# A change to a kernel

A Trainium2 kernel in raw Bass. Each change is traced through the code before it is run; then its result is given, and at the end why.

## The inputs

From the reference program:

~~~python
kernel_name = 'mk_seq_preln_d2_jaxref_r8_b31a83'
~~~

The reference program's inputs, by name, type and shape:

~~~text
L0_attn_x: float32 [16, 256, 128]
L0_attn_Wqkv: float32 [128, 384]
L0_attn_bqkv: float32 [384]
L0_attn_Wout: float32 [128, 128]
L0_attn_bout: float32 [128]
L0_ffn_wf: float32 [128, 128]
L0_ffn_uf: float32 [128, 128]
L0_ffn_bf: float32 [128]
L0_ffn_wi: float32 [128, 128]
L0_ffn_ui: float32 [128, 128]
L0_ffn_bi: float32 [128]
L0_ffn_wc: float32 [128, 128]
L0_ffn_uc: float32 [128, 128]
L0_ffn_bc: float32 [128]
L0_ffn_wo: float32 [128, 128]
L0_ffn_uo: float32 [128, 128]
L0_ffn_bo: float32 [128]
L0_ffn_in_c: float32 [128]
L1_attn_w_qkv: float32 [384, 128]
L1_attn_w_out: float32 [128, 128]
L1_ffn_Wr: float32 [128, 16]
L1_ffn_br: float32 [16]
L1_ffn_W1: float32 [16, 128, 256]
L1_ffn_b1: float32 [16, 256]
L1_ffn_W2: float32 [16, 256, 128]
L1_ffn_b2: float32 [16, 128]
~~~

## The kernel

This version passes the check below. Parts that the changes do not touch are left out, as marked.

~~~python
from contextlib import ExitStack
import concourse.bass as bass
from concourse import mybir
F32 = mybir.dt.float32
BF16 = mybir.dt.bfloat16
I32 = mybir.dt.int32
U32 = mybir.dt.uint32
ALU = mybir.AluOpType
ACT = mybir.ActivationFunctionType
AX = mybir.AxisListType
P = 128
B = 16
S = 256
D = 128
H = 16
HD = D // H
# ... lines 17 to 19 left out
RING = 3
PARTS = 3
PAIRS = 6 * HD
SCALE = HD ** -0.5
# ... lines 24 to 27 left out
class Signal:
    def __init__(self, nc, ctx, name, per=1):
        self.sem = ctx.enter_context(nc.semaphore(name))
        self.per = per
    def at(self, b, part=None):
        value = b * self.per + (self.per if part is None else part)
        assert not isinstance(value, int) or value > 0
        return value
    def due(self, b, part=None):
        value = b * self.per + (self.per if part is None else part)
        return not isinstance(value, int) or value > 0
def steady(eng, t):
    eng.nop(nofuse=True)
def newton_steps(t, pool, root, mark, b):
    y, u, v = root[:, 0, :], root[:, 1, :], root[:, 3, :]
    j = 0
    for _ in range(NEWTON):
        if j:
            pool.wait_ge(mark.sem, mark.at(b, j))
        pool.tensor_tensor(u, y, y, ALU.mult).then_inc(mark.sem, 1)
        pool.wait_ge(mark.sem, mark.at(b, j + 1))
        pool.tensor_tensor(u, u, v, ALU.mult).then_inc(mark.sem, 1)
        pool.wait_ge(mark.sem, mark.at(b, j + 2))
        steady(pool, t)
        pool.tensor_scalar(u, u, -0.5, 1.5, ALU.mult, ALU.add).then_inc(mark.sem, 1)
# ... lines 53 to 58 stand in the diff
    def sig(name, per=1):
        return Signal(nc, ctx, name, per)
    with ExitStack() as scope:
        def psum(name, cols=512):
            return scope.enter_context(nc.psum_tensor(name, [P, cols], F32))
        def tmp(name, shape, dt=F32):
            return scope.enter_context(nc.sbuf_tensor(name, shape, dt))
        X, XN2T, state = t["X"], t["XN2T"], t["state"]
        ident, ident16 = t["ident"], t["ident16"]
        Wqkv, Wout = tmp("Wqkv", [P, 3 * D]), tmp("Wout", [P, D])
        bqk, bqk_s = tmp("bqk", [P, 2]), tmp("bqk_s", [P, 2])
        bv, bo = tmp("bv", [P, D]), tmp("bo", [P, D])
        gates_w, gates_u, gates_uh = tmp("gates_w", [P, 3, D]), tmp("gates_u", [P, 3, D]), tmp("gates_uh", [P, 3, D])
        gates_b, gates_bh = tmp("gates_b", [P, 3]), tmp("gates_bh", [P, 3])
        c_start, zeros = tmp("c_start", [P, 1]), tmp("zeros", [P, S])
# ... lines 74 to 82 left out
        KS = [tmp(f"KS_{r}", [PAIRS + PARTS, H, S], BF16) for r in range(RING)]
        V = [tmp(f"V_{r}", [P, TT, H, 32]) for r in range(RING)]
        negmax = tmp("negmax", [P, TT, H])
        maxrest = tmp("maxrest", [P, TT, H])
        maxpart = tmp("maxpart", [P, TT, PARTS, H], BF16)
        maxT = tmp("maxT", [PARTS * H, S], BF16)
        probs = [tmp(f"probs_{r}", [P, 4, S]) for r in range(2)]
        OT = [tmp(f"OT_{r}", [P, NG, S]) for r in range(RING)]
        rz = tmp("rz", [P, TT, H])
        on = tmp("on", [P, TT, D])
# ... lines 93 to 100 left out
        p_out = psum("p_out")
        p_misc = psum("p_misc")
        scratch = [nc.dram_tensor(f"scratch_{r}", [2, PARTS, HD, H, S], BF16).ap() for r in range(RING)]
# ... lines 104 to 110 stand in the diff
        norm_a = sig("norm_a", 2)
        xnT_p = sig("xnT_p")
        xnT_s = sig("xnT_s")
# ... lines 114 to 153 left out
        def pipeline(eng, iteration):
            for n in range(-1, PEEL):
                iteration(n, n % RING)
            with eng.Fori(0, (B - 1 - PEEL) // RING, 1) as k:
                for c in range(RING):
                    iteration(k * RING + (PEEL + c), (PEEL + c) % RING)
            for n in range(B - 1, LAST):
                iteration(n, n % RING)
        def active(n, lag):
            return not isinstance(n, int) or 0 <= n - lag < B
        def at(n, first):
            return isinstance(n, int) and n == first
        block = scope.enter_context(nc.Block())
        @block.sync
        def _(sp):
            xv = t["x_dram"].rearrange("(n p) d -> p n d", p=P)
            sp.dma_start(X[:, 0:2, :], xv[:, 0:2, :]).then_inc(x_in[0].sem, 16)
            sp.dma_start(Wqkv[:, :], t["Wqkv"]).then_inc(w_in.sem, 16)
            sp.dma_start(bqk[:, :], t["bqk"]).then_inc(w_in.sem, 16)
# ... lines 173 to 187 stand in the diff
                    if stack_in.due(b - 1):
                        sp.wait_ge(stack_in.sem, stack_in.at(b - 1))
                    for i in range(PARTS):
                        if i == 0:
                            sp.wait_ge(qk_s.sem, qk_s.at(b))
                        else:
                            sp.wait_ge(split.sem, split.at(b, 1 + i))
                        for j in range(2):
# ... lines 196 to 201 stand in the diff
                    for i in range(PARTS):
                        k = PARTS - i
                        src = scratch[r][0, i].rearrange("(o d) h t -> o d (h t)", o=1)
                        sp.dma_start(QS[r][first:first + k * HD, :, :], src.broadcast_to([k, HD, H * S])).then_inc(stack_in.sem, 16)
                        sp.dma_start(KS[r][first:first + k * HD, :, :], scratch[r][1, 0:k].rearrange("k d h t -> (k d) (h t)"))\
                            .then_inc(stack_in.sem, 16)
                        first += k * HD
                if active(n, 1):
# ... lines 210 to 212 left out
                    for i in range(PARTS):
                        sp.dma_start(QS[q][PAIRS + i:PAIRS + i + 1, :, :], maxT[i * H:(i + 1) * H, :])\
                            .then_inc(maxrow_in.sem, 16)
                    sp.wait_ge(maxrow_in.sem, maxrow_in.at(b))
                    steady(sp, t)
# ... lines 218 to 235 stand in the diff
                        pool.wait_ge(parts_out.sem, parts_out.at(n - 1))
                    pool.tensor_tensor(part[:, 2, :, :], rest[:, :, :], part[:, 1, :, :], ALU.subtract).then_inc(split.sem, 1)
                if active(n, -1):
                    pool.wait_ge(seed_a.sem, seed_a.at(n + 1))
                    newton(root1[(r + 1) % RING], newton_a, n + 1)
                if active(n, 2):
                    b, q = n - 2, (r - 2) % RING
                    if x1_s.due(b - RING):
                        pool.wait_ge(x1_s.sem, x1_s.at(b - RING))
                    steady(pool, t)
                    pool.tensor_tensor(xb[q][:, :, :], X[:, bass.ds(2 * b, 2), :],
                                       bo[:, :].rearrange("p (o d) -> p o d", o=1).broadcast_to([P, TT, D]), ALU.add)\
                        .then_inc(xb_s.sem, 1)
                if active(n, 3):
                    b, q = n - 3, (r - 3) % RING
                    pool.wait_ge(seed_b.sem, seed_b.at(b))
                    newton(root2[q], newton_b, b)
            pipeline(pool, iteration)
        @block.vector
        def _(dve):
# ... lines 256 to 258 left out
            for r in range(RING):
                dve.memset(V[r][:, :, :, HD:HD + 1], 1.0).then_inc(t["v_set"].sem, 1)
            dve.wait_ge(t["v_set"].sem, 6)
            def layer_stats(b, stats, mv, root, st, sd, prev_norm):
                steady(dve, t)
                for i in range(TT):
                    dve.bn_stats(stats[:, i, :], X[:, 2 * b + i, :]).then_inc(st.sem, 1)
# ... lines 266 to 272 left out
                dve.tensor_scalar(root[:, 3, :], mv[:, :, 1], EPS, None, ALU.add).then_inc(sd.sem, 1)
# ... lines 274 to 284 left out
            def row_max(b, u):
# ... lines 286 to 290 left out
                dve.tensor_reduce(negmax[:, i, 2 * hp:2 * hp + 2], p_max[u % 2][:, :].rearrange("p (h k) -> p h k", h=2),
                                  AX.X, ALU.max, negate=True).then_inc(max_s.sem, 1)
# ... lines 293 to 301 left out
                dve.tensor_copy(hs[1], maxrest[:, :, :]).then_inc(msplit.sem, 1)
                dve.wait_ge(msplit.sem, msplit.at(b, 3))
                dve.tensor_tensor(hs[2], maxrest[:, :, :], hs[1], ALU.subtract).then_inc(msplit.sem, 2)
# ... lines 305 to 311 stand in the diff
                dve.scalar_tensor_tensor(out=cb[:, :], in0=gate[:, 1, :], scalar=1.0, in1=gate[:, 2, :], op0=ALU.add, op1=ALU.mult)\
                    .then_inc(cell.sem, 1)
                dve.wait_ge(cell.sem, cell.at(b, 2))
                dve.scalar_tensor_tensor(out=state[:, :], in0=ca[:, :], scalar=0.5, in1=cb[:, :], op0=ALU.mult, op1=ALU.add)\
                    .then_inc(cell.sem, 1)
            def quotient(b, i):
# ... lines 318 to 321 left out
                dve.reciprocal(rz[:, i, :], heads[:, :, HD]).then_inc(rz_s.sem, 1)
                dve.wait_ge(rz_s.sem, rz_s.at(b, i + 1))
                dve.tensor_tensor(on[:, i, :].rearrange("p (h d) -> p h d", d=HD), heads[:, :, 0:HD],
                                  rz[:, i, :].rearrange("p (h o) -> p h o", o=1).broadcast_to([P, H, HD]), ALU.mult)\
                    .then_inc(on_s.sem, 1)
            def iteration(n, r):
# ... lines 328 to 333 stand in the diff
                        units = [lambda u=u: row_max(n, u) for u in MAX_BEFORE]
                    units += [lambda: None] * (3 - len(units))
                    units[0]()
                    if s == 2 and active(n, 0):
# ... lines 338 to 340 left out
                        dve.tensor_tensor(V[r][:, :, :, 0:HD], p_misc[:, 0:S].rearrange("p (i h d) -> p i h d", i=TT, d=HD),
                                          bv[:, :].rearrange("p (o h d) -> p o h d", o=1, d=HD).broadcast_to([P, TT, H, HD]), ALU.add)\
# ... lines 343 to 386 left out
        @block.scalar
        def _(act):
            def iteration(n, r):
                for s in range(8):
# ... lines 391 to 395 left out
                    if s == 1 and active(n, 0):
                        act.wait_ge(qk_p.sem, qk_p.at(n))
                        if parts_out.due(n - 1):
                            act.wait_ge(parts_out.sem, parts_out.at(n - 1))
# ... lines 400 to 406 stand in the diff
                                               bias=(bqk_s if j == 0 else bqk)[:, j:j + 1], scale=sc).then_inc(qk_s.sem, 1)
                    if s == 4 and active(n, 3):
# ... lines 409 to 420 left out
                    if s == 6 and active(n, 1):
# ... lines 422 to 425 left out
                        act.activation(maxT[:, :], p_misc[0:PARTS * H, 0:S // 2].bitcast(BF16), ACT.Copy).then_inc(maxT_s.sem, 1)
# ... lines 427 to 446 left out
                    if s == 7 and active(n, 4):
                        b = n - 4
                        act.wait_ge(gc_p.sem, gc_p.at(b))
                        act.activation(gate[:, 2, :], p_misc[:, 0:S], ACT.Tanh, bias=gates_b[:, 2:3]).then_inc(gc_s.sem, 1)
# ... lines 451 to 458 left out
        def _(pe):
# ... lines 460 to 494 left out
            def misc(n, r, at_slot):
# ... lines 496 to 563 left out
                if at_slot == "6b" and active(n, 4):
# ... lines 565 to 570 left out
                    for j in range(2):
                        pe.matmul(p_misc[:, j * S:(j + 1) * S], gates_w[:, j, :], xn2T[:, :], start=True, stop=False)
                        mm = pe.matmul(p_misc[:, j * S:(j + 1) * S], gates_uh[:, j, :], state[:, :], start=False, stop=True)
                    mm.then_inc(gfi_p.sem, 1)
                if at_slot == "7b" and active(n, 4):
                    pe.wait_ge(gfi_s.sem, gfi_s.at(b4))
                    pe.matmul(p_misc[:, 0:S], gates_w[:, 2, :], xn2T[:, :], start=True, stop=False)
                    pe.matmul(p_misc[:, 0:S], gates_uh[:, 2, :], state[:, :], start=False, stop=True).then_inc(gc_p.sem, 1)
            def iteration(n, r):
                q1, q2 = (r - 1) % RING, (r - 2) % RING
# ... lines 581 to 587 stand in the diff
                    if s == 7 and active(n, 0):
                        pe.wait_ge(stack_in.sem, stack_in.at(n))
                        units = [lambda u=u: maxima(n, r, u) for u in MAX_BEFORE]
# ... lines 591 to 606 left out
E = 16
HID = 256
TOP = 2
TOKENS = B * S
REGION = TOKENS + P
TILES = 80
ROW = D + 2
# ... lines 614 to 616 left out
def linear_attention_and_routing(nc, ctx, t):
    def sig(name, per=1):
        return Signal(nc, ctx, name, per)
    with ExitStack() as scope:
        def psum(name, cols=512):
            return scope.enter_context(nc.psum_tensor(name, [P, cols], F32))
        def tmp(name, shape, dt=F32):
            return scope.enter_context(nc.sbuf_tensor(name, shape, dt))
        X, XN2T, state, ident = t["X"], t["XN2T"], t["state"], t["ident"]
        w = t["w2"]
        count = t["count"]
# ... lines 628 to 671 left out
        LAST, PEEL = B + 5, 7
        def active(n, lag):
            return not isinstance(n, int) or 0 <= n - lag < B
        def at(n, first):
            return isinstance(n, int) and n == first
        def pipeline(eng, iteration):
            for n in range(PEEL):
                iteration(n, n % PAIR)
            with eng.Fori(0, (B - 1 - PEEL) // PAIR, 1) as k:
                for c in range(PAIR):
                    iteration(k * PAIR + (PEEL + c), (PEEL + c) % PAIR)
# ... lines 683 to 688 stand in the diff
            pool.tensor_scalar(uoh[:, :], w["uo"][:, :], 0.5, None, ALU.mult).then_inc(s2.sem, 1)
            for r in range(PAIR):
                pool.memset(KVones[r][:, :, D:D + H], 1.0).then_inc(s2.sem, 1)
            for r in range(PAIR):
                pool.iota(pay[r][:, :, :, D + 1], pattern=[[1, TOP], [2 * P, TT]], base=r * TOP * S, channel_multiplier=2,
                          allow_small_or_imprecise_dtypes=True).then_inc(s2.sem, 1)
            def iteration(n, r):
                o = 1 - r
                if active(n, 5):
                    b = n - 5
                    pool.wait_ge(pos_s.sem, pos_s.at(b))
                    if ids_up.due(b - PAIR, 1):
                        pool.wait_ge(ids_up.sem, ids_up.at(b - PAIR))
                    pool.wait_ge(gate_in.sem, gate_in.at(b))
                    pool.wait_ge(nm4.sem, nm4.at(b))
                    if sent.due(b - 1):
                        pool.wait_ge(sent.sem, sent.at(b - 1))
                    steady(pool, t)
                    for i in range(TT):
                        for k in range(TOP):
                            pool.indirect_dma_start(out=disp, out_offset=bass.IndirectOffsetOnAxis(ap=pos[o][:, i, k:k + 1], axis=0),
                                                    in_=pay[o][:, k, i, :], in_offset=None).then_inc(sent.sem, 16)
                if active(n, 4) and not (isinstance(n, int) and n - 4 < PAIR):
                    b = n - 4
                    pool.wait_ge(sent.sem, sent.at(b - PAIR))
                    steady(pool, t)
                    pool.tensor_scalar(pay[r][:, :, :, D + 1], pay[r][:, :, :, D + 1], float(PAIR * TOP * S), None, ALU.add)\
                        .then_inc(ids_up.sem, 1)
                if active(n, 4):
                    b = n - 4
                    pool.wait_ge(nm4.sem, nm4.at(b))
                    steady(pool, t)
                    pool.tensor_tensor(X[:, bass.ds(2 * b, 2), :], X[:, bass.ds(2 * b, 2), :], pay[r][:, 0, :, 0:D], ALU.add)\
                        .then_inc(res.sem, 1)
                if active(n, 1):
                    b = n - 1
                    pool.wait_ge(t_s.sem, t_s.at(b))
                    if el_s.due(b - PAIR):
                        pool.wait_ge(el_s.sem, el_s.at(b - PAIR))
                    pool.tensor_tensor(rot[o][:, :, :], t1[:, :, :], t2[:, :, :], ALU.add).then_inc(rot_s.sem, 1)
            pipeline(pool, iteration)
        @block.vector
        def _(dve):
            def root_step(m, r, step):
# ... lines 733 to 736 left out
                if step == 0:
# ... lines 738 to 745 left out
                    dve.tensor_scalar(v, mv[r][:, :, 1], EPS, None, ALU.add).then_inc(sd.sem, 1)
# ... lines 747 to 749 left out
                elif step == 2:
                    dve.wait_ge(sd.sem, sd.at(m, 2))
                    dve.tensor_scalar(y.bitcast(I32), u.bitcast(I32), -1.0, float(MAGIC), ALU.mult, ALU.add).then_inc(sd.sem, 1)
                elif newton < 3 * NEWTON:
# ... lines 754 to 757 left out
                    if newton % 3 == 0:
                        dve.tensor_tensor(u, y, y, ALU.mult).then_inc(nw.sem, 1)
                    elif newton % 3 == 1:
                        dve.scalar_tensor_tensor(out=u, in0=u, scalar=-0.5, in1=v, op0=ALU.mult, op1=ALU.mult).then_inc(nw.sem, 1)
                    else:
                        dve.scalar_tensor_tensor(out=y, in0=u, scalar=1.5, in1=y, op0=ALU.add, op1=ALU.mult).then_inc(nw.sem, 1)
                else:
                    dve.wait_ge(nw.sem, nw.at(m, 3 * NEWTON))
                    dve.scalar_tensor_tensor(out=shift, in0=mv[r][:, :, 0], scalar=-1.0, in1=y, op0=ALU.mult, op1=ALU.mult).then_inc(nw.sem, 1)
            def wide(ap, shape):
                return ap.broadcast_to(shape)
            def iteration(n, r):
# ... lines 770 to 777 left out
                if active(n, 0):
# ... lines 779 to 781 left out
                    dve.tensor_tensor(zs[r][:, :], p_h[:, 0:S], UC[:, :], ALU.add).then_inc(z_s.sem, 1)
                if active(n, 5):
# ... lines 784 to 786 left out
                    if at(n, 5):
                        dve.wait_ge(t["count_set"].sem, 2)
# ... lines 789 to 791 left out
                    dve.tensor_tensor(nxt[:, :], p_r[:, 96:96 + E], cur[:, :], ALU.add).then_inc(pos_s.sem, 1)
                if active(n, 5):
                    b = n - 5
                    dve.wait_ge(pos_s.sem, pos_s.at(b, 2))
                    dve.tensor_tensor(mine[:, :, :, :], hot[o][:, :, :, :],
                                      wide(place[:, :, :].rearrange("p i (o e) -> p i o e", o=1), [P, TT, TOP, E]), ALU.mult).then_inc(pos_s.sem, 1)
                if active(n, 5):
                    b = n - 5
                    dve.wait_ge(pos_s.sem, pos_s.at(b, 3))
                    dve.tensor_reduce(posf[:, :, :], mine[:, :, :, :], AX.X, ALU.add).then_inc(pos_s.sem, 1)
# ... lines 802 to 815 left out
                if active(n, 0):
                    dve.wait_ge(x2_s.sem, x2_s.at(n))
                    steady(dve, t)
                    for i in range(TT):
                        dve.bn_stats(stats3[r][:, i, :], X[:, 2 * n + i, :]).then_inc(st3.sem, 1)
                if active(n, 3):
# ... lines 822 to 824 left out
                    for i in range(TT):
                        dve.bn_stats(stats4[o][:, i, :], X[:, 2 * b + i, :]).then_inc(st4.sem, 1)
# ... lines 827 to 852 left out
                if active(n, 1):
# ... lines 854 to 858 left out
                    dve.tensor_tensor(t1[:, :, :], qkp, w["cosf"][:, :, :], ALU.mult).then_inc(t_s.sem, 1)
# ... lines 860 to 880 left out
                if active(n, 2):
# ... lines 882 to 885 left out
                    dve.tensor_tensor(KVm[:, :], p_kvo[:, 0:D + H], w["kv_mask"][:, :], ALU.mult).then_inc(kv_s.sem, 1)
# ... lines 887 to 912 left out
                if active(n, 4):
# ... lines 914 to 916 left out
                    dve.tensor_tensor(z[:, :], best[:, :, 0], best[:, :, 1], ALU.add).then_inc(pay_s.sem, 1)
                if active(n, 2):
# ... lines 919 to 922 left out
                    dve.tensor_scalar(den[:, :, :], outs[:, :, D:D + H], 1e-6, None, ALU.max).then_inc(o_s.sem, 1)
# ... lines 924 to 938 left out
                    dve.tensor_tensor(hot[r][:, :, :, :], wide(w["iota_e"][:, :].rearrange("p (a o e) -> p a o e", a=1, o=1), [P, TT, TOP, E]),
                                      wide(wheref[:, :, :].rearrange("p i (k o) -> p i k o", o=1), [P, TT, TOP, E]), ALU.is_equal)\
                        .then_inc(hot_s.sem, 1)
                if active(n, 2):
                    b = n - 2
                    dve.wait_ge(o_s.sem, o_s.at(b, 2))
                    dve.tensor_tensor(on3[:, :, :].rearrange("p i (h d) -> p i h d", d=HD), outs[:, :, 0:D].rearrange("p i (h d) -> p i h d", d=HD),
                                      wide(den[:, :, :].rearrange("p i (h o) -> p i h o", o=1), [P, TT, H, HD]), ALU.mult).then_inc(o_s.sem, 1)
# ... lines 947 to 950 left out
                if active(n, 4):
# ... lines 952 to 955 left out
                    dve.tensor_tensor(sel[r][:, :, :], hot[r][:, :, 0, :], hot[r][:, :, 1, :], ALU.add).then_inc(sel_s.sem, 1)
                if active(n, 4):
                    b = n - 4
                    dve.wait_ge(pay_s.sem, pay_s.at(b, 3))
                    dve.tensor_tensor(pay[r][:, :, :, D], best[:, :, 0:TOP].rearrange("p i k -> p k i"),
                                      wide(z[:, :].rearrange("p (o i) -> p o i", o=1), [P, TOP, TT]), ALU.mult).then_inc(gate_in.sem, 1)
            pipeline(dve, iteration)
        @block.scalar
        def _(act):
# ... lines 965 to 1042 left out
        def _(pe):
            if t["cell"].due(B - 1):
                pe.wait_ge(t["cell"].sem, t["cell"].at(B - 1))
            pe.wait_ge(s2.sem, 5)
            pe.wait_ge(w["loaded"].sem, w["loaded"].at(0))
            pe.matmul(p_u[:, 0:S], uoh[:, :], state[:, :], start=True, stop=True).then_inc(uc_ready.sem, 1)
# ... lines 1049 to 1144 left out
def experts(nc, ctx, t):
    def sig(name, per=1):
        return Signal(nc, ctx, name, per)
    with ExitStack() as scope:
        def psum(name, cols=512):
            return scope.enter_context(nc.psum_tensor(name, [P, cols], F32))
        def tmp(name, shape, dt=F32):
            return scope.enter_context(nc.sbuf_tensor(name, shape, dt))
        w, X, ident, disp, back = t["w2"], t["X"], t["ident"], t["disp"], t["back"]
        count = t["count"]
        R3 = 8
        fill = tmp("fill", [P, ROW])
# ... lines 1157 to 1193 left out
        block = scope.enter_context(nc.Block())
        POOL_SUMS = (2, 6)
        def last_sum(eng, chunks):
            for c in chunks:
                sl = X[:, c * NB:(c + 1) * NB, :]
                eng.wait_ge(yb_in[c].sem, yb_in[c].at(0))
                eng.tensor_tensor(sl, sl, yb[c][:, :, 0:D], ALU.add).then_inc(sum_s[c].sem, 1)
                eng.wait_ge(sum_s[c].sem, sum_s[c].at(0, 1))
                eng.tensor_tensor(sl, sl, yb[c][:, :, D:2 * D], ALU.add).then_inc(sum_s[c].sem, 1)
        PADS = (6, 11, E)
        def fill_tiles(eng, q, low, high):
            eng.wait_ge(fill_s.sem, 4)
            if t["sent"].due(B - 1):
                eng.wait_ge(t["sent"].sem, t["sent"].at(B - 1))
            eng.wait_ge(plan.sem, plan.at(0, 1))
            for e in range(low, high):
                end = eng.value_load(endi[0:1, e:e + 1], min_val=e * REGION, max_val=e * REGION + TOKENS)
                eng.dma_start(disp[bass.ds(end, P), :], fill[:, :]).then_inc(pad[q].sem, 16)
        @block.gpsimd
        def _(pool):
            pool.memset(fill[:, 0:D + 1], 0.0).then_inc(fill_s.sem, 1)
            pool.memset(fill[:, D + 1:ROW], NOWHERE).then_inc(fill_s.sem, 1)
            for i in range(2):
                pool.memset(tiles[i][:, 0:E // 2], 0.0).then_inc(fill_s.sem, 1)
            fill_tiles(pool, 2, PADS[1], PADS[2])
            def step(i, k, r):
                if i is None:
                    return
                pool.wait_ge(y_s.sem, y_s.at(i))
                pool.wait_ge(to_s.sem, to_s.at(i))
                steady(pool, t)
                pool.indirect_dma_start(out=back, out_offset=bass.IndirectOffsetOnAxis(ap=to[r][:, 0:1], axis=0), in_=y[r][:, :],
                                        in_offset=None, bounds_check=TOP * TOKENS - 1, oob_is_err=False).then_inc(yout[r].sem, 16)
            pipeline(pool, step)
            last_sum(pool, POOL_SUMS)
        @block.sync
        def _(sp):
            fill_tiles(sp, 0, 0, PADS[0])
            sp.dma_start(disp[E * REGION:E * REGION + P, :], fill[:, :]).then_inc(pad[0].sem, 16)
            sp.wait_ge(pad[0].sem, 16 * (PADS[0] + 1))
            sp.wait_ge(pad[1].sem, 16 * (PADS[1] - PADS[0]))
            sp.wait_ge(pad[2].sem, 16 * (PADS[2] - PADS[1]))
            sp.wait_ge(table.sem, 1)
            def step(i, k, r):
                if i is None:
                    return
                at = sp.value_load(tablei[0:1, 1, bass.ds(i, 1)], min_val=0, max_val=E * REGION)
                if x_p.due(i - R3):
                    sp.wait_ge(x_p.sem, x_p.at(i - R3))
                if to_s.due(i - R3):
                    sp.wait_ge(to_s.sem, to_s.at(i - R3))
                if y_s.due(i - R3):
                    sp.wait_ge(y_s.sem, y_s.at(i - R3))
                steady(sp, t)
                sp.dma_start(rows[r][:, :], disp[bass.ds(at, P), :]).then_inc(rows_in[r].sem, 16)
            pipeline(sp, step)
            for r in range(R3):
                if yout[r].due(TILES // R3 - 1):
                    sp.wait_ge(yout[r].sem, yout[r].at(TILES // R3 - 1))
            bv = back.rearrange("(n p k) d -> p n (k d)", p=P, k=TOP)
            ov = t["out"].rearrange("(n p) d -> p n d", p=P)
            for c in range(2 * B // NB):
                sp.dma_start(yb[c][:, :, :], bv[:, c * NB:(c + 1) * NB, :]).then_inc(yb_in[c].sem, 16)
            for c in range(2 * B // NB):
                sp.wait_ge(sum_s[c].sem, sum_s[c].at(0))
                sp.dma_start(ov[:, c * NB:(c + 1) * NB, :], X[:, c * NB:(c + 1) * NB, :]).then_inc(out_done.sem, 16)
            sp.wait_ge(out_done.sem, 16 * (2 * B // NB))
        @block.vector
        def _(dve):
            n = [0]
            def then(ins, mark=plan):
# ... lines 1265 to 1270 stand in the diff
            dve.wait_ge(fill_s.sem, 4)
            z = E // 2
            then(dve.tensor_tensor(full[:, :], count[:, :], w["region"][:, :], ALU.subtract))
            then(dve.tensor_scalar(counti[:, :], full[:, :], float(P - 1), None, ALU.add))
            then(dve.tensor_scalar(counti[:, :], counti[:, :], 7, None, ALU.logical_shift_right))
            then(dve.tensor_copy(tiles[0][:, z:], counti[:, :]))
            for j, s in enumerate((1, 2, 4, 8)):
                a, b = tiles[j % 2], tiles[(j + 1) % 2]
                then(dve.tensor_tensor(b[:, z:], a[:, z:], a[:, z - s:z - s + E], ALU.add))
            cum = tiles[0][:, z:]
            then(dve.tensor_scalar(passed[:, :], cum, w["iota_t"][:, 0:1], None, ALU.is_le))
            then(dve.tensor_tensor(prev[:, :], passed[:, :], cum, ALU.mult))
            then(dve.tensor_reduce(here[:, 0:1], passed[:, :], AX.X, ALU.add))
            then(dve.tensor_reduce(prevt[:, :], prev[:, :], AX.X, ALU.max))
            then(dve.tensor_tensor(prevt[:, :], w["iota_t"][:, 0:1], prevt[:, :], ALU.subtract))
            then(dve.tensor_scalar(prevt[:, :], prevt[:, :], float(P), None, ALU.mult))
            then(dve.scalar_tensor_tensor(out=here[:, 1:2], in0=here[:, 0:1], scalar=float(REGION), in1=prevt[:, :], op0=ALU.mult, op1=ALU.add))
            then(dve.tensor_scalar(here[:, 1:2], here[:, 1:2], float(E * REGION), None, ALU.min))
# ... lines 1289 to 1293 left out
            def step(i, k, r):
                if i is not None:
# ... lines 1296 to 1300 left out
                    dve.tensor_copy(w1[r][:, :], w["W1"][:, bass.ds(e, 1), :].rearrange("p o c -> p (o c)")).then_inc(w_s.sem, 1)
# ... lines 1302 to 1305 left out
                for j, q, kq in behind(i, k, r, 2):
# ... lines 1307 to 1309 left out
                    dve.tensor_scalar(y[q][:, :], p_y[q % 2][:, 0:D], rows[q][:, D:D + 1], None, ALU.mult).then_inc(y_s.sem, 1)
            pipeline(dve, step)
            last_sum(dve, [c for c in range(2 * B // NB) if c not in POOL_SUMS])
        @block.scalar
        def _(act):
            fill_tiles(act, 1, PADS[0], PADS[1])
            def step(i, k, r):
                if i is not None:
                    act.wait_ge(x_p.sem, x_p.at(i))
                    if hid_p.due(i - R3):
                        act.wait_ge(hid_p.sem, hid_p.at(i - R3))
                    act.activation(xT[r][:, :], p_x[r % 2][:, 0:P], ACT.Copy).then_inc(x_s.sem, 1)
                for j, q, _ in behind(i, k, r, 1):
                    act.wait_ge(hid_p.sem, hid_p.at(j))
                    act.wait_ge(w_s.sem, w_s.at(j))
                    if y_p.due(j - R3):
                        act.wait_ge(y_p.sem, y_p.at(j - R3))
                    for c in range(2):
                        act.activation(hid[q][:, c, :], p_hid[q % 2][:, c * P:(c + 1) * P], ACT.Gelu, bias=w1[q][:, HID + c:HID + c + 1])\
                            .then_inc(hid_s.sem, 1)
# ... lines 1330 to 1335 stand in the diff
            pe.wait_ge(table.sem, 1)
            def step(i, k, r):
                if i is not None:
                    pe.wait_ge(rows_in[r].sem, rows_in[r].at(k))
                    if x_s.due(i - 2):
                        pe.wait_ge(x_s.sem, x_s.at(i - 2))
                    pe.transpose(p_x[r % 2][:, 0:P], rows[r][:, 0:D], ident[:, :]).then_inc(x_p.sem, 1)
                for j, q, _ in behind(i, k, r, 1):
                    pe.wait_ge(x_s.sem, x_s.at(j))
                    pe.wait_ge(w_s.sem, w_s.at(j))
                    if hid_s.due(j - 2):
                        pe.wait_ge(hid_s.sem, hid_s.at(j - 2))
                    for c in range(2):
                        mm = pe.matmul(p_hid[q % 2][:, c * P:(c + 1) * P], w1[q][:, c * P:(c + 1) * P], xT[q][:, :], start=True, stop=True)
                    mm.then_inc(hid_p.sem, 1)
                for j, q, _ in behind(i, k, r, 2):
                    e = pe.value_load(tablei[0:1, 0, bass.ds(j, 1)], min_val=0, max_val=E - 1)
                    if y_s.due(j - 2):
                        pe.wait_ge(y_s.sem, y_s.at(j - 2))
                    pe.matmul(p_y[q % 2][:, 0:D], w["one_row"][:, :], w["b2"][0:1, bass.ds(e, 1), :].rearrange("p o c -> p (o c)"),
                              start=True, stop=False)
                    pe.wait_ge(hid_s.sem, hid_s.at(j))
                    for c in range(2):
                        mm = pe.matmul(p_y[q % 2][:, 0:D], hid[q][:, c, :], w["W2"][:, bass.ds(e, 1), c, :].rearrange("p o c -> p (o c)"),
                                       start=False, stop=(c == 1))
                    mm.then_inc(y_p.sem, 1)
            pipeline(pe, step)
def program(nc, x, Wqkv, bqk, bv, Wout, bout, gates_w, gates_u, gates_b, in_c, wo, uo, bo, Wqkv2, Wout2, Wr, br, W1, W2, b2, cosf, sinf, out):
    with ExitStack() as ctx:
        def sb(name, shape, dt=F32):
            return ctx.enter_context(nc.sbuf_tensor(name, shape, dt))
        t = dict(x_dram=x, Wqkv=Wqkv, bqk=bqk, bv=bv, Wout=Wout, bout=bout, gates_w=gates_w, gates_u=gates_u, gates_b=gates_b,
                 in_c=in_c, out=out)
        t["X"], t["XN2T"], t["state"] = sb("X", [P, 2 * B, D]), sb("XN2T", [P, B, S]), sb("state", [P, S])
        t["ident"], t["ident16"] = sb("ident", [P, P]), sb("ident16", [P, P], BF16)
        t["disp"] = nc.dram_tensor("disp", [E * REGION + P, ROW], F32).ap()
        t["back"] = nc.dram_tensor("back", [TOP * TOKENS, D], F32).ap()
        t["count"] = sb("count", [P, E])
        w = t["w2"] = dict(wo=sb("wo", [P, D]), uo=sb("uo", [P, D]), bo=sb("bo2", [P, 1]), Wqkv2=sb("Wqkv2", [P, 3 * D]),
                           Wout2=sb("Wout2", [P, D]), Wr=sb("Wr", [P, E]), br=sb("br", [1, E]), cosf=sb("cosf", [P, TT, 2 * D]),
                           sinf=sb("sinf", [P, TT, 2 * D]), W1=sb("W1", [P, E, HID + 2]), W2=sb("W2", [P, E, 2, D]),
# ... lines 1377 to 1418 stand in the diff
def kernel(**inputs):
    import numpy as np
# ... lines 1421 to 1425 left out
    angle = np.arange(S, dtype=np.float32)[:, None] * (1.0 / 10000.0 ** (np.arange(0, HD, 2, dtype=np.float32) / HD))[None, :]
    cos, sin = np.cos(angle), np.sin(angle)
    factors = np.array([SCALE, 1.0], np.float32)[None, :, None, None, None]
    full = lambda lo, hi: np.broadcast_to(factors * np.stack([lo, hi], 1)[:, None, None], (S, 2, H, 2, HD // 2))
    table = lambda a: np.ascontiguousarray(a.reshape(TT, P, 2 * D).transpose(1, 0, 2)).astype(np.float32)
    b1 = g["L1_ffn_b1"].reshape(E, 2, P).transpose(2, 0, 1)
    laid = {
        "x": g["L0_attn_x"].reshape(TOKENS, D),
        "Wqkv": g["L0_attn_Wqkv"], "bqk": bqkv[:2 * D].reshape(2, P).T, "bv": bqkv[2 * D:],
# ... lines 1435 to 1457 left out
~~~

## The check

Each version is built for the chip and then run in the instruction-level simulator with its race detector on. The run must end, and the outputs must be finite and agree with the reference within bounds. A version can fail by a data race, a semaphore race, a deadlock, NaN or inf, wrong values, a read of memory that it has not written, or a refusal by the build. The simulator fills memory that was never written with NaN and refuses most reads of bytes that still belong to an earlier tile.

## Change 1, to the kernel above

~~~diff
--- before.py
+++ after.py
@@ -53,6 +53,34 @@
         pool.wait_ge(mark.sem, mark.at(b, j + 3))
         pool.tensor_tensor(y, y, u, ALU.mult).then_inc(mark.sem, 1)
         j += 4
+def constants(pool, t, w):
+    n = 0
+    fills = [(t["ident"], 0.0), (t["ident16"], 0.0), (w["kv_mask"], 1.0), (w["before"], 1.0),
+             (w["ones16"], 1.0), (w["one_row"], 1.0)]
+    for m, value in fills:
+        pool.memset(m[:, :], value).then_inc(t["const_steps"].sem, 1)
+    n += len(fills)
+    pool.iota(w["iota_e"][:, :], pattern=[[1, E]], base=0, channel_multiplier=0, allow_small_or_imprecise_dtypes=True)\
+        .then_inc(t["const_steps"].sem, 1)
+    pool.iota(w["iota_t"][:, :], pattern=[[0, 1]], base=0, channel_multiplier=1, allow_small_or_imprecise_dtypes=True)\
+        .then_inc(t["const_steps"].sem, 1)
+    n += 2
+    for m in (w["region"], t["count"]):
+        pool.iota(m[:, :], pattern=[[REGION, E]], base=0, channel_multiplier=0, allow_small_or_imprecise_dtypes=True)\
+            .then_inc(t["count_set"].sem, 1)
+    pool.wait_ge(t["const_steps"].sem, n)
+    for m in (t["ident"], t["ident16"]):
+        pool.affine_select(out=m[:, :], in_=m[:, :], compare_op=ALU.not_equal, fill=1.0, base=0, pattern=[[-1, P]],
+                           channel_multiplier=1).then_inc(t["consts"].sem, 1)
+    pool.affine_select(out=w["before"][:, :], in_=w["before"][:, :], compare_op=ALU.is_gt, fill=0.0, base=0,
+                       pattern=[[1, P]], channel_multiplier=-1).then_inc(t["consts"].sem, 1)
+    for step, (op, base, sign) in enumerate(((ALU.is_ge, 0, 1), (ALU.is_ge, HD - 1, -1))):
+        m = w["kv_mask"][:, 0:D].rearrange("p (h d) -> p h d", d=HD)
+        pool.affine_select(out=m, in_=m, compare_op=op, fill=0.0, base=base, pattern=[[-HD * sign, H], [0, HD]],
+                           channel_multiplier=sign).then_inc(t["consts"].sem, 1)
+        pool.affine_select(out=w["kv_mask"][:, D:D + H], in_=w["kv_mask"][:, D:D + H], compare_op=op, fill=0.0, base=base,
+                           pattern=[[-HD * sign, H]], channel_multiplier=sign).then_inc(t["consts"].sem, 1)
+        pool.wait_ge(t["consts"].sem, 5 + 2 * step)
 def attention_and_recurrence(nc, ctx, t, out_dbg=None):
     def sb(name, shape, dt=F32):
         return ctx.enter_context(nc.sbuf_tensor(name, shape, dt))
@@ -104,7 +132,7 @@
         x_in = [sig(f"x_in{i}") for i in range(3)]
         w_in = sig("w_in")
         consts = t["consts"]
-        setup_done = sig("setup_done", 8)
+        setup_done, ones_set = sig("setup_done", 5), sig("ones_set", RING)
         stats_a = sig("stats_a", 4)
         seed_a = sig("seed_a", 3)
         newton_a = sig("newton_a", 4 * NEWTON)
@@ -173,15 +201,15 @@
             sp.dma_start(bv[:, :], t["bv"].partition_broadcast(P)).then_inc(w_in.sem, 16)
             sp.dma_start(bo[:, :], t["bout"].partition_broadcast(P)).then_inc(w_in.sem, 16)
             sp.dma_start(X[:, 2:4, :], xv[:, 2:4, :]).then_inc(x_in[1].sem, 16)
-            sp.dma_start(X[:, 4:2 * B, :], xv[:, 4:2 * B, :]).then_inc(x_in[2].sem, 16)
             sp.dma_start(Wout[:, :], t["Wout"]).then_inc(w_in.sem, 16)
             sp.dma_start(gates_w[:, :, :], t["gates_w"]).then_inc(w_in.sem, 16)
             sp.dma_start(gates_u[:, :, :], t["gates_u"]).then_inc(w_in.sem, 16)
             sp.dma_start(gates_b[:, :], t["gates_b"]).then_inc(w_in.sem, 16)
             sp.dma_start(c_start[:, :], t["in_c"]).then_inc(w_in.sem, 16)
+            sp.dma_start(X[:, 4:2 * B, :], xv[:, 4:2 * B, :]).then_inc(x_in[2].sem, 16)
             def iteration(n, r):
-                if at(n, 2):
-                    for dst, src in t["w2_loads"]:
+                for step in range(5):
+                    for dst, src in t["w2_loads"][2 * step:2 * step + 2] if at(n, step + 1) else []:
                         sp.dma_start(dst[tuple(slice(None) for _ in dst.shape)], src).then_inc(t["w2"]["loaded"].sem, 16)
                 if active(n, 0):
                     b = n
@@ -196,6 +224,8 @@
                             sp.dma_start(scratch[r][j, i].rearrange("d h t -> h d t"), part[:, i, j, :])\
                                 .then_inc(parts_out.sem, 16)
                     sp.wait_ge(parts_out.sem, parts_out.at(b))
+                    if at(n, 0):
+                        sp.wait_ge(ones_set.sem, RING)
                     if score_p.due(b - RING):
                         sp.wait_ge(score_p.sem, score_p.at(b - RING))
                     first = 0
@@ -218,18 +248,20 @@
             pipeline(sp, iteration)
         @block.gpsimd
         def _(pool):
-            for r in range(RING):
-                pool.memset(KS[r][:, :, :], 1.0).then_inc(setup_done.sem, 1)
-            pool.wait_ge(w_in.sem, w_in.at(0, 16 * 9))
-            pool.tensor_scalar(bqk_s[:, :], bqk[:, :], SCALE, None, ALU.mult).then_inc(setup_done.sem, 1)
-            pool.tensor_scalar(gates_uh[:, :, :], gates_u[:, :, :], 0.5, None, ALU.mult).then_inc(setup_done.sem, 1)
-            pool.tensor_scalar(gates_bh[:, :], gates_b[:, :], 0.5, None, ALU.mult).then_inc(setup_done.sem, 1)
-            pool.memset(zeros[:, :], 0.0).then_inc(setup_done.sem, 1)
-            pool.wait_ge(setup_done.sem, 7)
-            pool.tensor_scalar(state[:, :], zeros[:, :], c_start[:, 0:1], 2.0, ALU.add, ALU.mult)\
-                .then_inc(setup_done.sem, 1)
+            constants(pool, t, t["w2"])
+            def setup():
+                pool.wait_ge(w_in.sem, w_in.at(0, 16 * 9))
+                pool.tensor_scalar(bqk_s[:, :], bqk[:, :], SCALE, None, ALU.mult).then_inc(setup_done.sem, 1)
+                pool.memset(zeros[:, :], 0.0).then_inc(setup_done.sem, 1)
+                pool.tensor_scalar(gates_uh[:, :, :], gates_u[:, :, :], 0.5, None, ALU.mult).then_inc(setup_done.sem, 1)
+                pool.tensor_scalar(gates_bh[:, :], gates_b[:, :], 0.5, None, ALU.mult).then_inc(setup_done.sem, 1)
+                pool.wait_ge(setup_done.sem, 4)
+                pool.tensor_scalar(state[:, :], zeros[:, :], c_start[:, 0:1], 2.0, ALU.add, ALU.mult)\
+                    .then_inc(setup_done.sem, 1)
             newton = lambda root, mark, b: newton_steps(t, pool, root, mark, b)
             def iteration(n, r):
+                if at(n, 0):
+                    setup()
                 if active(n, 0):
                     pool.wait_ge(split.sem, split.at(n, 2))
                     if parts_out.due(n - 1):
@@ -305,7 +337,7 @@
             def step_cell(b):
                 dve.wait_ge(gfi_s.sem, gfi_s.at(b))
                 if at(b, 0):
-                    dve.wait_ge(setup_done.sem, 8)
+                    dve.wait_ge(setup_done.sem, 5)
                 dve.scalar_tensor_tensor(out=ca[:, :], in0=gate[:, 0, :], scalar=1.0, in1=state[:, :], op0=ALU.add, op1=ALU.mult)\
                     .then_inc(cell.sem, 1)
                 dve.wait_ge(gc_s.sem, gc_s.at(b))
@@ -328,6 +360,9 @@
                 for i in range(3):
                     if at(n, i - 1):
                         dve.wait_ge(x_in[i].sem, 16)
+                if at(n, 0):
+                    for q in range(RING):
+                        dve.memset(KS[q][32:, :, :], 1.0).then_inc(ones_set.sem, 1)
                 for s in range(8):
                     units = [lambda u=u: row_max(n - 1, u) for u in MAX_AT[s]] if active(n, 1) else []
                     if s == 7 and active(n, 0):
@@ -400,7 +435,7 @@
                         if split.due(n - 1):
                             act.wait_ge(split.sem, split.at(n - 1))
                         if at(n, 0):
-                            act.wait_ge(setup_done.sem, 8)
+                            act.wait_ge(setup_done.sem, 1)
                         for j, sc in enumerate((SCALE, 1.0)):
                             for dst in (qk[r][:, j, :], part[:, 0, j, :]):
                                 act.activation(dst, p_misc[:, j * S:(j + 1) * S], ACT.Identity,
@@ -581,7 +616,8 @@
                 if at(n, -1):
                     pe.wait_ge(w_in.sem, w_in.at(0, 16 * 9))
                     pe.wait_ge(consts.sem, t["n_consts"])
-                    pe.wait_ge(setup_done.sem, 8)
+                if at(n, 1):
+                    pe.wait_ge(setup_done.sem, 5)
                     pe.wait_ge(t["v_set"].sem, 6)
                 for s in range(8):
                     units = [lambda u=u: maxima(n - 1, q1, u) for u in MAX_AT[s]] if active(n, 1) else []
@@ -683,6 +719,10 @@
             for n in range(B - 1, LAST):
                 iteration(n, n % PAIR)
         block = scope.enter_context(nc.Block())
+        @block.sync
+        def _(sp):
+            for dst, src in t["w3_loads"]:
+                sp.dma_start(dst[tuple(slice(None) for _ in dst.shape)], src).then_inc(w["loaded3"].sem, 16)
         @block.gpsimd
         def _(pool):
             pool.wait_ge(w["loaded"].sem, w["loaded"].at(0))
@@ -1265,6 +1305,7 @@
                 n[0] += 1
                 ins.then_inc(mark.sem, 1)
                 dve.wait_ge(mark.sem, n[0])
+            dve.wait_ge(w["loaded3"].sem, w["loaded3"].at(0))
             if t["pos_s"].due(B - 1):
                 dve.wait_ge(t["pos_s"].sem, t["pos_s"].at(B - 1))
             then(dve.tensor_copy(endi[:, :], count[:, :]))
@@ -1330,6 +1371,7 @@
             pipeline(act, step)
         @block.tensor
         def _(pe):
+            pe.wait_ge(w["loaded3"].sem, w["loaded3"].at(0))
             pe.wait_ge(plan.sem, plan.at(0, PLAN_STEPS))
             for i in range(2):
                 pe.transpose(p_x[0][0:1, i * TILES:(i + 1) * TILES], here[0:TILES, i:i + 1], ident[0:TILES, 0:TILES]).then_inc(table_p.sem, 1)
@@ -1377,42 +1419,13 @@
                            b2=sb("b2", [1, E, D]), kv_mask=sb("kv_mask", [P, D + H]),
                            before=sb("before", [P, P], BF16), ones16=sb("ones16", [P, P], BF16), iota_e=sb("iota_e", [P, E]),
                            iota_t=sb("iota_t", [P, 1]), region=sb("region", [P, E]), one_row=sb("one_row", [1, P]),
-                           loaded=Signal(nc, ctx, "loaded", 16 * 12))
+                           loaded=Signal(nc, ctx, "loaded", 16 * 9), loaded3=Signal(nc, ctx, "loaded3", 16 * 3))
         for name in ("consts", "v_set", "count_set", "const_steps"):
             t[name] = Signal(nc, ctx, name)
-        with nc.Block() as block:
-            @block.gpsimd
-            def _(pool):
-                n = 0
-                fills = [(t["ident"], 0.0), (t["ident16"], 0.0), (w["kv_mask"], 1.0), (w["before"], 1.0),
-                         (w["ones16"], 1.0), (w["one_row"], 1.0)]
-                for m, value in fills:
-                    pool.memset(m[:, :], value).then_inc(t["const_steps"].sem, 1)
-                n += len(fills)
-                pool.iota(w["iota_e"][:, :], pattern=[[1, E]], base=0, channel_multiplier=0, allow_small_or_imprecise_dtypes=True)\
-                    .then_inc(t["const_steps"].sem, 1)
-                pool.iota(w["iota_t"][:, :], pattern=[[0, 1]], base=0, channel_multiplier=1, allow_small_or_imprecise_dtypes=True)\
-                    .then_inc(t["const_steps"].sem, 1)
-                n += 2
-                for m in (w["region"], t["count"]):
-                    pool.iota(m[:, :], pattern=[[REGION, E]], base=0, channel_multiplier=0, allow_small_or_imprecise_dtypes=True)\
-                        .then_inc(t["count_set"].sem, 1)
-                pool.wait_ge(t["const_steps"].sem, n)
-                for m in (t["ident"], t["ident16"]):
-                    pool.affine_select(out=m[:, :], in_=m[:, :], compare_op=ALU.not_equal, fill=1.0, base=0, pattern=[[-1, P]],
-                                       channel_multiplier=1).then_inc(t["consts"].sem, 1)
-                pool.affine_select(out=w["before"][:, :], in_=w["before"][:, :], compare_op=ALU.is_gt, fill=0.0, base=0,
-                                   pattern=[[1, P]], channel_multiplier=-1).then_inc(t["consts"].sem, 1)
-                for step, (op, base, sign) in enumerate(((ALU.is_ge, 0, 1), (ALU.is_ge, HD - 1, -1))):
-                    m = w["kv_mask"][:, 0:D].rearrange("p (h d) -> p h d", d=HD)
-                    pool.affine_select(out=m, in_=m, compare_op=op, fill=0.0, base=base, pattern=[[-HD * sign, H], [0, HD]],
-                                       channel_multiplier=sign).then_inc(t["consts"].sem, 1)
-                    pool.affine_select(out=w["kv_mask"][:, D:D + H], in_=w["kv_mask"][:, D:D + H], compare_op=op, fill=0.0, base=base,
-                                       pattern=[[-HD * sign, H]], channel_multiplier=sign).then_inc(t["consts"].sem, 1)
-                    pool.wait_ge(t["consts"].sem, 5 + 2 * step)
         t["n_consts"] = 7
         t["w2_loads"] = [(w["wo"], wo), (w["uo"], uo), (w["bo"], bo), (w["Wqkv2"], Wqkv2), (w["Wout2"], Wout2), (w["Wr"], Wr),
-                         (w["br"], br), (w["cosf"], cosf), (w["sinf"], sinf), (w["W1"], W1), (w["W2"], W2), (w["b2"], b2)]
+                         (w["br"], br), (w["cosf"], cosf), (w["sinf"], sinf)]
+        t["w3_loads"] = [(w["W1"], W1), (w["W2"], W2), (w["b2"], b2)]
         attention_and_recurrence(nc, ctx, t)
         linear_attention_and_routing(nc, ctx, t)
         experts(nc, ctx, t)
~~~

### Trace

1. Diff, in order.
- New `constants(pool, t, w)`: the old first block's body (const_steps, count_set, consts).
- `setup_done` goes from 8 to 5; new `ones_set` with per 3.
- sync: the `X[:, 4:2 * B]` load moves behind the weights; w2 loads go out in pairs at n=1..5; at n=0 SP waits for `ones_set` before the stack DMAs.
- gpsimd: `constants` first, `KS` memsets dropped, setup moved to the start of iteration 0.
- vector: `step_cell` waits for 5; at n=0 it memsets `KS[q][32:]`.
- scalar: waits for setup_done 1 instead of 8.
- tensor: the setup_done and v_set waits move from n=-1 to n=1.
- Phase 2: a new sync body loads W1, W2, b2 on `loaded3`. Phase 3: vector and tensor wait for `loaded3`.
- `program`: the first block is removed; `loaded` is 144, `loaded3` is 48.

2. Constants. Do any readers run ahead now that the separate block is gone? Increments on const_steps: 6 memsets + 2 iotas = 8, and n = 8. On consts: 2 + 1 + 2 = 5, where step 0 waits for 5; then 2 more, and step 1 waits for 7. `n_consts` is 7. PE waits `pe.wait_ge(consts.sem, t["n_consts"])` at n=-1, before its slots, so ident and ident16 are complete. Masks, iotas and ones are read in phases 2 and 3; Pool itself has waited const_steps 8 and consts 7 before anything it signals later, such as s2. `count` and `region` go through count_set 2, which vector waits for at n=5 of phase 2, before its phase 3 work. `E` is a module global, bound before any call. `constants` waits on no other engine, so PE cannot be held by it.

3. Setup on Pool. Pool runs iteration(-1), where `active(n, -1)` gives newton for b=0; that needs only seed_a. Iteration 0 then starts with `setup()`. It waits for w_in 144: Wqkv, bqk, bv, bo, Wout, gates_w, gates_u, gates_b, c_start are nine DMAs, so 144 means all have landed. Then bqk_s is 1, zeros 2, gates_uh 3, gates_bh 4, wait 4, state 5. The wait orders zeros before the state op reads it. The total of 5 matches the constant. Any setup_done wait in unprinted lines cannot be checked; the printed ones are all changed.

4. Does ACT's wait for 1 cover what it reads? `bias=(bqk_s if j == 0 else bqk)`: bqk_s is the first increment. Each Q7 core takes its shares in order and, as the Trainium skill's GPSIMD page states, an instruction completes only when all eight cores are done, so a later instruction cannot complete ahead of bqk_s and supply the 1. bqk itself landed before Pool passed w_in. Both are ordered.

5. ACT formerly got gates_bh from the wait for 8; who orders it now? The forget/input gate activations (lines partly unseen) belong to lag 4 and use the result of `gfi_p`. PE increments gfi_p at n=4, after `pe.wait_ge(setup_done.sem, 5)` at n=1. The candidate tanh with `gates_b` waits for gc_p, also from PE after w_in. PE's own gates_uh and state reads sit behind the same wait. Vector's first state access is behind setup_done 5. So the narrower ACT wait loses nothing on these paths.

6. PE from n=-1 to n=0 without setup_done and v_set: what does it read? Wqkv (w_in), ident (consts), and at s=7 of n=0 `maxima`, behind `stack_in.at(n)`. V enters the probability product only after the scores of an earlier sequence, so at n=1 or later; the v_set wait stands before all slots of n=1. Vector sets v_set before its pipeline, so the wait is met.

7. KS. PAIRS = 48, 51 partitions; rows 48..50 must hold ones. `KS[q][32:, :, :]` writes rows 32..50, starting on a quadrant boundary. Rows 0..47 come from DMA: k = 3, 2, 1 times HD 8 gives 24 + 16 + 8 = 48. Rows 32..47 are written twice: could the memset land on top of the DMA? SP has `sp.wait_ge(ones_set.sem, RING)` at n=0 before `first = 0`, and three memsets give 3. All three buffers are therefore finished before the first stack DMA. PE sees the ones transitively: memset, ones_set, SP, stack_in, PE. No one rewrites rows 48..50 in the printed lines.

8. Cycle? SP at n=0 waits for ones_set; vector issues the memsets at the head of its iteration 0, before any slot, and reaches it after n=-1, which needs x_in[0] and Pool newton. ACT at n=0 needs setup_done 1, and Pool does setup before its split wait. PE at n=1 needs 5, already due in Pool's iteration 0. No cycle.

9. w2 loads. Nine entries: steps 0..4 take 2, 2, 2, 2, 1 at n=1..5. `at` needs an int n, so n=5 must lie in the peeled trips. PEEL is left out. `(B - 1 - PEEL) // RING` with B-1 = 15 covers every trip only for PEEL 0, 3, 6, 9..., and a symbolic trip treats `active(n, 4)` as true, so n must be at least 4 there, and `x1_s.due(b - RING)` with b = n-2 needs n ≥ 5. So PEEL is at least 6 and n=5 is an int. All nine are issued: 144, equal to `16 * 9`. Waits use `loaded.at(0)`, which follows.

10. X reorder: vector waits for x_in[2] at n=1, before stats of b=2. The semaphore, not queue order, protects it.

11. loaded3. Three DMAs, 48. Readers of W1 are vector's `w1[r]` copy; of W2 and b2, PE. Both engines wait for 48 at the start of phase 3. ACT reads only the copy `w1[q]` after w_s. The tensors are outer allocations, so no phase scope reuses their bytes. Whether unprinted phase 2 lines already hold a sync body is not visible; the diff adds one ahead of gpsimd.

12. Weighing: no fault found. The riskiest new access is the vector memset over KS rows 32..47, which the stack DMAs also write; `sp.wait_ge(ones_set.sem, RING)` closes it. Remaining risk lies in unprinted setup_done users and PEEL. The forecast is a pass.

Verdict before the run: it passes the check (chance of passing: 87 in 100).

### Result

The version passed the check.

## Why change 1 passed

A near version failed with a data race:

~~~text
RaceCondition: Serialization hazard (Pool instruction with Q7 core 2 writing SBUF partitions 32-47 then Pool instruction with Q7 core 0 writing SBUF partitions 32-47): the earlier instruction is Pool instruction #36 and engine Pool is only synchronized with Pool instructions through #33 when the current instruction issues; two Q7 cores both reading, or both writing, the same 16 SBUF partitions at the same time can corrupt data and hang the Pool engine (seen on trn2 hardware). Make the Pool engine wait for the earlier instruction's completion before it issues the current one.
Earlier instruction:
[cut]
~~~

From that version to this one (the hunks that bear on the fault; 4 others are left out):

~~~diff
--- before.py
+++ after.py
@@ -221,10 +249,9 @@
         @block.gpsimd
         def _(pool):
+            constants(pool, t, t["w2"])
             def setup():
                 pool.wait_ge(w_in.sem, w_in.at(0, 16 * 9))
                 pool.tensor_scalar(bqk_s[:, :], bqk[:, :], SCALE, None, ALU.mult).then_inc(setup_done.sem, 1)
                 pool.memset(zeros[:, :], 0.0).then_inc(setup_done.sem, 1)
-                for r in range(RING):
-                    pool.memset(KS[r][32:, :, :], 1.0).then_inc(ones_set.sem, 1)
                 pool.tensor_scalar(gates_uh[:, :, :], gates_u[:, :, :], 0.5, None, ALU.mult).then_inc(setup_done.sem, 1)
                 pool.tensor_scalar(gates_bh[:, :], gates_b[:, :], 0.5, None, ALU.mult).then_inc(setup_done.sem, 1)
@@ -334,4 +361,7 @@
                     if at(n, i - 1):
                         dve.wait_ge(x_in[i].sem, 16)
+                if at(n, 0):
+                    for q in range(RING):
+                        dve.memset(KS[q][32:, :, :], 1.0).then_inc(ones_set.sem, 1)
                 for s in range(8):
                     units = [lambda u=u: row_max(n - 1, u) for u in MAX_AT[s]] if active(n, 1) else []
~~~

The easiest place to break was the fill of `KS` rows 32 to 50. `dve.memset(KS[q][32:, :, :], 1.0)` puts it on the vector engine; the near version issued the same fill on Pool, with the same `ones_set` increments.

There, `pool.memset(KS[r][32:, :, :], 1.0)` starts at partition 32. Pool's cores are counted from the operand's start, so core 0 writes 32-47 and core 1 writes 48-50. An instruction starting at partition 0 gives 32-47 to core 2. The message names this pair: core 2, then core 0, with Pool synchronized only through #33 while the earlier one is #36. The cut text hides #36; it is likely `pool.memset(zeros[:, :], 0.0)` or the `bqk_s` scaling just before the fills, with no wait between.

The rule comes from the message: two cores both writing the same 16 partitions at once are a hazard, even in different tensors. The Trainium skill's GPSIMD page adds that consecutive Pool instructions are no barrier between cores.

Every printed Pool operand of this phase now starts at partition 0. The move keeps the data order: `sp.wait_ge(ones_set.sem, RING)` holds the stack DMAs, which also write rows 32 to 47, until all three memsets finish. Moving `constants` is likely not what mattered: the message fits the `KS` lines.

The trace in hindsight. The forecast was right. It rested mainly on step 7, which tied the memset to the stack DMAs through `ones_set`, count 3. 

It is incomplete: step 12 names the vector memset but weighs it only against the stack DMAs, and no step asks what the same fill would do on Pool, so the core overlap that sank the near version was not weighed.

Step 5 (`gates_bh`), step 6 (where V is read), step 8 (vector's work at n=-1) and step 10 (when b=2 is read) rest on left-out lines. Step 9 infers `PEEL` of at least 6. The pass settles in the simulator the doubts on unprinted `setup_done` users, `PEEL` and the added sync body. It settles nothing about the chip.

To carry over. When a memset of a partition slice such as `[32:]` sits on Pool or moves to or from it, count the Q7 cores from the slice's start and look for a completion wait against unfinished Pool instructions with another start, even on other tensors.
